# A change to a kernel

A Trainium2 kernel in raw Bass. Each change is traced through the code before it is run; then its result is given, and at the end why.

## The inputs

The reference program's inputs, by name, type and shape:

~~~text
x: float32 [8, 256, 128]
ctx_1024: float32 [8, 256, 128]
g_xattn: float32 [1]
g_ffn: float32 [1]
L0_xattn_Wq: float32 [128, 128]
L0_xattn_bq: float32 [128]
L0_xattn_Wk: float32 [128, 128]
L0_xattn_bk: float32 [128]
L0_xattn_Wv: float32 [128, 128]
L0_xattn_bv: float32 [128]
L0_xattn_Wo: float32 [128, 128]
L0_xattn_bo: float32 [128]
L0_ffn_wg: float32 [128, 8]
L0_ffn_W: float32 [8, 128, 128]
L0_ffn_b: float32 [8, 128]
~~~

## The kernel

This version passes the check below.

~~~python
from contextlib import ExitStack
import concourse.bass as bass
from concourse import mybir
ALU = mybir.AluOpType
ACT = mybir.ActivationFunctionType
AX = mybir.AxisListType
F32 = mybir.dt.float32
BF16 = mybir.dt.bfloat16
P = 128
NB = 8
SEQ = 256
D = 128
H = 16
HD = D // H
TILES = SEQ // P
PAIRS = H // 2
HALF = PAIRS // 2
EXPERTS = 8
CAPACITY = NB * SEQ // EXPERTS
SLOTS = 6
HROWS = SLOTS * HD
QROWS = 2 * HROWS
KROWS = QROWS + 2
UNITS = 16
SCALE = float(HD) ** -0.5
EPS = 1e-5
DMA = 16
def build(nc, x, ctx_in, g_xattn, g_ffn, Wq, bq, Wk, bk, Wv, bv, Wo, bo, wg, W, b_exp, out):
    es = ExitStack()
    with es:
        def sb(name, shape, dt=F32):
            return es.enter_context(nc.sbuf_tensor(name, shape, dt))
        def bank(name):
            return es.enter_context(nc.psum_tensor(name, [P, 512], F32))
        def sem(name):
            return es.enter_context(nc.semaphore(name))
        q_scr = [nc.dram_tensor(f"q_scr{i}", (SLOTS, P, SEQ), BF16, kind="Internal").ap() for i in range(2)]
        k_scr = [nc.dram_tensor(f"k_scr{i}", (SLOTS, P, SEQ), BF16, kind="Internal").ap() for i in range(2)]
        ident = sb("ident", [P, P])
        identb = sb("identb", [P, P], BF16)
        before = sb("before", [P, P], BF16)
        ones = sb("ones", [P, P], BF16)
        rank = sb("rank", [P, TILES, EXPERTS])
        minus_half = sb("minus_half", [P, TILES])
        w_raw = sb("w_raw", [P, 4, D])
        we_raw = sb("we_raw", [P, EXPERTS, D])
        wqT = sb("wqT", [P, 2, HD, PAIRS])
        wkT = sb("wkT", [P, 2, HD, PAIRS])
        wvT = sb("wvT", [P, D])
        woT = sb("woT", [P, D])
        weT = sb("weT", [P, EXPERTS, D])
        wg_sb = sb("wg_sb", [P, EXPERTS])
        bq_col = sb("bq_col", [P, 1])
        bk_col = sb("bk_col", [P, 1])
        bv_row = sb("bv_row", [P, D])
        bo_row = sb("bo_row", [P, D])
        gbo_row = sb("gbo_row", [P, D])
        be_sb = sb("be_sb", [EXPERTS, D])
        gates = sb("gates", [P, 2])
        warm = sb("warm", [P, 1])
        tg = sb("tg", [P, 2])
        xin = [sb(f"xin{i}", [P, TILES, D]) for i in range(2)]
        cin = [sb(f"cin{i}", [P, TILES, D]) for i in range(2)]
        xres = [sb(f"xres{i}", [P, TILES, D]) for i in range(2)]
        stat1 = sb("stat1", [P, TILES, 6])
        mv1 = sb("mv1", [P, TILES, 2])
        var1 = sb("var1", [P, TILES])
        rstd1 = sb("rstd1", [P, TILES])
        xn = sb("xn", [P, TILES, D])
        frontT = [sb(f"frontT{i}", [P, 2, SEQ]) for i in range(2)]
        qk = sb("qk", [P, 2, SEQ])
        parts = sb("parts", [P, 3, 2, SEQ], BF16)
        rest = sb("rest", [P, 2, SEQ])
        qz = [sb(f"qz{i}", [P, 2, 2, HALF, SEQ], BF16) for i in range(2)]
        kst = [sb(f"kst{i}", [P, PAIRS, SEQ], BF16) for i in range(2)]
        vaug = [sb(f"vaug{i}", [P, TILES, H, 32]) for i in range(2)]
        negmax = sb("negmax", [P, 2, TILES, 2, HALF])
        mneg = sb("mneg", [P, 2, TILES, 2, 2 * HALF], BF16)
        mT = [sb(f"mT{i}", [4 * HALF, SEQ], BF16) for i in range(2)]
        probs = sb("probs", [P, UNITS, 2, SEQ])
        o_sb = sb("o_sb", [P, 2, SEQ])
        rsum = sb("rsum", [P, TILES * HALF * 2, 2])
        attn = sb("attn", [P, TILES, D])
        attnT = sb("attnT", [P, SEQ])
        x2 = [sb(f"x2_{i}", [P, TILES, D]) for i in range(2)]
        stat2 = sb("stat2", [P, TILES, 6])
        mv2 = sb("mv2", [P, TILES, 2])
        var2 = sb("var2", [P, TILES])
        rstd2 = sb("rstd2", [P, TILES])
        x2n = sb("x2n", [P, TILES, D])
        x2T = [sb(f"x2T{i}", [P, SEQ]) for i in range(2)]
        lmax = sb("lmax", [P, TILES])
        lsub = sb("lsub", [P, TILES, EXPERTS])
        lexp = sb("lexp", [P, TILES, EXPERTS])
        lsum = sb("lsum", [P, TILES])
        lrec = sb("lrec", [P, TILES])
        score = sb("score", [P, TILES, EXPERTS])
        smax = sb("smax", [P, TILES])
        chosen = sb("chosen", [P, TILES, EXPERTS], BF16)
        counts = sb("counts", [P, EXPERTS], BF16)
        gate = sb("gate", [P, TILES])
        kept = sb("kept", [P, TILES, EXPERTS])
        share = sb("share", [P, TILES, EXPERTS])
        shareT = sb("shareT", [EXPERTS, SEQ])
        scaled = [sb(f"scaled{t}", [P, EXPERTS, D]) for t in range(TILES)]
        fold4, fold2, fold1 = sb("fold4", [P, 4, D]), sb("fold2", [P, 2, D]), sb("fold1", [P, D])
        tail4, tail2, tail1 = sb("tail4", [P, 4, D]), sb("tail2", [P, 2, D]), sb("tail1", [P, 1, D])
        base = sb("base", [P, TILES, D])
        res = sb("res", [P, NB * TILES, D])
        peak_ps = [bank("peak_ps0"), bank("peak_ps1")]
        st_ps = [bank("st_ps0"), bank("st_ps1")]
        o_ps = bank("o_ps")
        front_ps = bank("front_ps")
        post_ps = bank("post_ps")
        y_ps = bank("y_ps")
        front_b = front_ps[:, :].bitcast(BF16)
        x_in, c_in = [sem("x_in0"), sem("x_in1")], [sem("c_in0"), sem("c_in1")]
        xr_in = sem("xr_in")
        split_out = sem("split_out")
        stack_in = [sem("stack_in0"), sem("stack_in1")]
        max_in = [sem("max_in0"), sem("max_in1")]
        stored = sem("stored")
        var1_ready, rstd1_ready, xn_ready = sem("var1_ready"), sem("rstd1_ready"), sem("xn_ready")
        frontT_mm, frontT_ready = sem("frontT_mm"), sem("frontT_ready")
        qk_mm, qk_ready = sem("qk_mm"), sem("qk_ready")
        part1_ready, rest_ready = sem("part1_ready"), sem("rest_ready")
        part2_ready, part3_ready = sem("part2_ready"), sem("part3_ready")
        v_mm, v_ready = sem("v_mm"), sem("v_ready")
        peak_mm, peak_read = sem("peak_mm"), sem("peak_read")
        hi_ready, mneg_ready = sem("hi_ready"), sem("mneg_ready")
        mT_mm, mT_ready = sem("mT_mm"), sem("mT_ready")
        st_mm, exp_ready = sem("st_mm"), sem("exp_ready")
        pv_mm = sem("pv_mm")
        o_ready, oT_mm, rsum_ready, attn_ready = sem("o_ready"), sem("oT_mm"), sem("rsum_ready"), sem("attn_ready")
        attnT_mm, attnT_ready, proj_mm = sem("attnT_mm"), sem("attnT_ready"), sem("proj_mm")
        xres_ready, x2_ready = sem("xres_ready"), sem("x2_ready")
        var2_ready, rstd2_ready, x2n_ready = sem("var2_ready"), sem("rstd2_ready"), sem("x2n_ready")
        x2T_mm, x2T_ready, logit_mm = sem("x2T_mm"), sem("x2T_ready"), sem("logit_mm")
        lsub_ready, lexp_ready, chosen_ready = sem("lsub_ready"), sem("lexp_ready"), sem("chosen_ready")
        gate_ready, loc_mm, kept_ready, share_ready = sem("gate_ready"), sem("loc_mm"), sem("kept_ready"), sem("share_ready")
        shareT_mm, shareT_ready = sem("shareT_mm"), sem("shareT_ready")
        bias_mm, base_ready, y_mm, scaled_ready = sem("bias_mm"), sem("base_ready"), sem("y_mm"), sem("scaled_ready")
        folded = sem("folded")
        res_ready = sem("res_ready")
        stat1_done, mv1_done = sem("stat1_done"), sem("mv1_done")
        stat2_done, mv2_done = sem("stat2_done"), sem("mv2_done")
        lmax_done, score_done, smax_done = sem("lmax_done"), sem("score_done"), sem("smax_done")
        lsum_done, lrec_done, counts_done = sem("lsum_done"), sem("lrec_done"), sem("counts_done")
        tail = sem("tail")
        wqk_in, wvo_in, we_in, small_in = sem("wqk_in"), sem("wvo_in"), sem("we_in"), sem("small_in")
        bias_in = sem("bias_in")
        ident_ready, const_ready, cleared, framed = sem("ident_ready"), sem("const_ready"), sem("cleared"), sem("framed")
        drawn = sem("drawn")
        wT_mm, wT_ready, weT_mm, weT_ready, tg_ready, gbo_ready = (
            sem("wT_mm"), sem("wT_ready"), sem("weT_mm"), sem("weT_ready"), sem("tg_ready"), sem("gbo_ready"))
        def wait(eng, s, batch, k=1, per=1, unit=1):
            if isinstance(batch, int):
                count = min(batch * per + k, NB * per)
                if count > 0:
                    eng.wait_ge(s, count * unit)
            else:
                eng.wait_ge(s, batch * (per * unit) + k * unit)
        def live(batch):
            return not isinstance(batch, int) or 0 <= batch < NB
        def front_in_step(n):
            return live(n + 2) and not (isinstance(n, int) and n == -1)
        def y_bank(batch, r):
            return (peak_ps + st_ps)[r] if isinstance(batch, int) and batch >= NB - 2 else y_ps
        def rows(ap, tile):
            return ap[:, bass.ds(tile, TILES), :]
        def tile_of(eng, batch):
            return batch * TILES if isinstance(batch, int) else eng.snap(batch * TILES)
        def steps(eng, step):
            for n in range(-2, 2):
                step(n, n % 2, n // 2)
            with eng.Fori(1, NB // 2 - 1) as two:
                step(two * 2, 0, two)
                step(two * 2 + 1, 1, two)
            for n in range(NB - 2, NB + 2):
                step(n, n % 2, n // 2)
        block = es.enter_context(nc.Block())
        @block.sync
        def _(sp):
            x_rows = x.rearrange("b (t p) d -> p (b t) d", p=P)
            c_rows = ctx_in.rearrange("b (t p) d -> p (b t) d", p=P)
            def load_first():
                sp.dma_start(xin[0][:], rows(x_rows, 0)).then_inc(x_in[0], DMA)
                sp.dma_start(cin[0][:], rows(c_rows, 0)).then_inc(c_in[0], DMA)
                for col, vector in ((bq_col, bq), (bk_col, bk)):
                    sp.dma_start(col[:], vector.rearrange("(p r d) -> r d p", r=2, d=HD),
                                 allow_slow_non_contiguous=True).then_inc(bias_in, DMA)
                sp.dma_start(xin[1][:], rows(x_rows, TILES)).then_inc(x_in[1], DMA)
                sp.dma_start(cin[1][:], rows(c_rows, TILES)).then_inc(c_in[1], DMA)
                sp.dma_start(w_raw[:, 2], Wv).then_inc(wvo_in, DMA)
                sp.dma_start(w_raw[:, 3], Wo).then_inc(wvo_in, DMA)
                sp.dma_start(we_raw[:], W.rearrange("e f h -> f e h")).then_inc(we_in, DMA)
                sp.dma_start(gates[:, 0:1], g_xattn.unsqueeze(0).broadcast_to([P, 1])).then_inc(small_in, DMA)
                sp.dma_start(gates[:, 1:2], g_ffn.unsqueeze(0).broadcast_to([P, 1])).then_inc(small_in, DMA)
                sp.dma_start(bv_row[:], bv.unsqueeze(0).broadcast_to([P, D])).then_inc(small_in, DMA)
                sp.dma_start(bo_row[:], bo.unsqueeze(0).broadcast_to([P, D])).then_inc(small_in, DMA)
                sp.dma_start(wg_sb[:], wg).then_inc(small_in, DMA)
                sp.dma_start(be_sb[:], b_exp).then_inc(small_in, DMA)
            def load_stack(batch, par, half):
                wait(sp, st_mm, batch - 2, UNITS // 2 * (half + 1), UNITS)
                wait(sp, split_out, batch, 6, 6, DMA)
                if isinstance(batch, int) and batch < 2:
                    sp.wait_ge(cleared, 4)
                pairs = slice(half * HALF, (half + 1) * HALF)
                for r in range(2):
                    for dst, scr in ((kst[par][r * HROWS:(r + 1) * HROWS, pairs, :], k_scr[par]),
                                     (qz[par][r * HROWS:(r + 1) * HROWS, half, r, :, :], q_scr[par])):
                        src = scr.rearrange("s (r d p) q -> r s d p q", r=2, d=HD)[r, :, :, pairs, :]
                        sp.dma_start(dst, src.rearrange("s d p q -> s d (p q)")).then_inc(stack_in[half], DMA)
            def load_max(batch, par, half):
                wait(sp, mT_ready, batch, half + 1, 2)
                sp.dma_start(qz[par][QROWS:KROWS, half].rearrange("a r p q -> a (r p) q"),
                             mT[half][:]).then_inc(max_in[half], DMA)
            def step(n, cur, two):
                nxt = 1 - cur
                front_tile, attend_tile = tile_of(sp, n + 2), tile_of(sp, n)
                if isinstance(n, int) and n == -2:
                    load_first()
                elif live(n + 2) and not (isinstance(n, int) and n == -1):
                    wait(sp, xn_ready, n)
                    sp.dma_start(xin[cur][:], rows(x_rows, front_tile)).then_inc(x_in[cur], DMA)
                    wait(sp, frontT_mm, n)
                    sp.dma_start(cin[cur][:], rows(c_rows, front_tile)).then_inc(c_in[cur], DMA)
                if live(n + 1):
                    load_stack(n + 1, nxt, 1)
                if live(n):
                    wait(sp, x2_ready, n - 2)
                    wait(sp, xres_ready, n - 1)
                    sp.dma_start(xres[cur][:], rows(x_rows, attend_tile)).then_inc(xr_in, DMA)
                    load_max(n, cur, 1)
                if live(n + 2):
                    for part, ready, q_slots, k_slots in (
                            (0, part1_ready, slice(0, 3), slice(1, 6, 2)),
                            (1, part2_ready, slice(3, 5), slice(2, 5, 2)),
                            (2, part3_ready, slice(5, 6), slice(0, 1))):
                        wait(sp, ready, n + 2)
                        for t, scr, slots in ((0, q_scr[cur], q_slots), (1, k_scr[cur], k_slots)):
                            dst = scr[slots].rearrange("s z q -> z s q")
                            src = parts[:, part, t, :].unsqueeze(1).broadcast_to(list(dst.shape))
                            sp.dma_start(dst, src).then_inc(split_out, DMA)
                if live(n + 1):
                    load_max(n + 1, nxt, 0)
                if live(n + 2):
                    load_stack(n + 2, cur, 0)
            steps(sp, step)
        @block.gpsimd
        def _(pool):
            nc.gpsimd.memset(ident[:], 0.0).then_inc(drawn, 1)
            pool.wait_ge(drawn, 1)
            nc.gpsimd.affine_select(out=ident[:], in_=ident[:], compare_op=ALU.not_equal, fill=1.0, base=0,
                                    pattern=[[-1, P]], channel_multiplier=1).then_inc(ident_ready, 1)
            nc.gpsimd.memset(minus_half[:], -0.5).then_inc(ident_ready, 1)
            for i in range(2):
                nc.gpsimd.memset(kst[i][:], 1.0).then_inc(cleared, 1)
            nc.gpsimd.memset(ones[:], 1.0).then_inc(drawn, 1)
            pool.wait_ge(ident_ready, 2)
            nc.gpsimd.tensor_copy(identb[:], ident[:]).then_inc(const_ready, 1)
            pool.wait_ge(drawn, 2)
            nc.gpsimd.affine_select(out=before[:], in_=ones[:], compare_op=ALU.is_gt, fill=0.0, base=0,
                                    pattern=[[1, P]], channel_multiplier=-1).then_inc(const_ready, 1)
            for e in range(EXPERTS):
                nc.gpsimd.memset(rank[:, :, e:e + 1], float(EXPERTS - e)).then_inc(const_ready, 1)
            def split(batch):
                wait(pool, part1_ready, batch)
                wait(pool, part2_ready, batch - 1)
                nc.gpsimd.tensor_tensor(rest[:], qk[:], parts[:, 0], ALU.subtract).then_inc(rest_ready, 1)
                wait(pool, part2_ready, batch)
                wait(pool, split_out, batch - 1, 6, 6, DMA)
                nc.gpsimd.tensor_tensor(parts[:, 2], rest[:], parts[:, 1], ALU.subtract).then_inc(part3_ready, 1)
            def fold(batch, t):
                parts_of = (scaled[t], fold4, fold2, fold1)
                for i in range(3):
                    if i == 0:
                        wait(pool, scaled_ready, batch, 2 * t + 2, 4)
                    else:
                        wait(pool, folded, batch, 3 * t + i, 6)
                    k = 4 >> i
                    dst = parts_of[i + 1][:] if k > 1 else fold1[:].unsqueeze(1)
                    nc.gpsimd.tensor_tensor(dst, parts_of[i][:, 0:k], parts_of[i][:, k:2 * k], ALU.add).then_inc(folded, 1)
                wait(pool, base_ready, batch)
                wait(pool, folded, batch, 3 * t + 3, 6)
                nc.gpsimd.tensor_tensor(rows(res[:], batch * TILES)[:, t], fold1[:], base[:, t], ALU.add).then_inc(res_ready, 1)
            def step(n, cur, two):
                nxt = 1 - cur
                if live(n + 2):
                    wait(pool, var1_ready, n + 2)
                    nc.gpsimd.tensor_tensor(rstd1[:], var1[:], minus_half[:], ALU.pow).then_inc(rstd1_ready, 1)
                if live(n - 1):
                    wait(pool, xr_in, n - 1, 1, 1, DMA)
                    if isinstance(n, int):
                        pool.wait_ge(gbo_ready, 1)
                    nc.gpsimd.tensor_tensor(xres[nxt][:], xres[nxt][:],
                                            gbo_row[:].unsqueeze(1).broadcast_to([P, TILES, D]),
                                            ALU.add).then_inc(xres_ready, 1)
                if live(n + 2):
                    split(n + 2)
                if live(n - 1):
                    wait(pool, var2_ready, n - 1)
                    nc.gpsimd.tensor_tensor(rstd2[:], var2[:], minus_half[:], ALU.pow).then_inc(rstd2_ready, 1)
                if live(n - 2):
                    fold(n - 2, 0)
                    if not (isinstance(n, int) and n == NB + 1):
                        fold(n - 2, 1)
            steps(pool, step)
        @block.scalar
        def _(act):
            act.dma_start(w_raw[:, 0], Wq).then_inc(wqk_in, DMA)
            act.dma_start(w_raw[:, 1], Wk).then_inc(wqk_in, DMA)
            o_rows = out.rearrange("b (t p) d -> p (b t) d", p=P)
            act.wait_ge(ident_ready, 1)
            nc.scalar.activation(warm[:], ident[:, 0:1], ACT.Exp)
            act.wait_ge(wT_mm, 2)
            nc.scalar.copy(wqT[:], front_ps[:, 0:D].rearrange("z (p r d) -> z r d p", r=2, d=HD)).then_inc(wT_ready, 1)
            nc.scalar.copy(wkT[:], front_ps[:, D:2 * D].rearrange("z (p r d) -> z r d p", r=2, d=HD)).then_inc(wT_ready, 1)
            act.wait_ge(bias_in, 2 * DMA)
            def late_setup():
                act.wait_ge(wT_mm, 4)
                nc.scalar.copy(wvT[:], post_ps[:, 0:D]).then_inc(wT_ready, 1)
                nc.scalar.copy(woT[:], post_ps[:, D:2 * D]).then_inc(wT_ready, 1)
                for half in range(2):
                    act.wait_ge(weT_mm, half + 1)
                    nc.scalar.copy(weT[:, 4 * half:4 * half + 4, :], st_ps[half][:]).then_inc(weT_ready, 1)
                act.wait_ge(small_in, 6 * DMA)
                nc.scalar.activation(tg[:], gates[:], ACT.Tanh).then_inc(tg_ready, 1)
            def copy_max(batch, half):
                wait(act, mT_mm, batch, half + 1, 2)
                wait(act, max_in[half], batch - 1, 1, 1, DMA)
                nc.scalar.copy(mT[half][:], front_b[0:4 * HALF, 0:SEQ]).then_inc(mT_ready, 1)
            def copy_front(batch, par):
                wait(act, frontT_mm, batch)
                nc.scalar.copy(frontT[par][:], front_ps[:]).then_inc(frontT_ready, 1)
            def copy_qk(batch):
                wait(act, qk_mm, batch)
                wait(act, rest_ready, batch - 1)
                for t, bias in ((0, bq_col), (1, bk_col)):
                    last = nc.scalar.activation(qk[:, t], front_ps[:, t * SEQ:(t + 1) * SEQ], ACT.Identity,
                                                bias=bias[:, 0:1])
                last.then_inc(qk_ready, 1)
                first_part(batch)
            def first_part(batch):
                wait(act, qk_ready, batch)
                wait(act, split_out, batch - 1, 6, 6, DMA)
                nc.scalar.copy(parts[:, 0], qk[:]).then_inc(part1_ready, 1)
            def scale(batch, r):
                t, first = r // 2, 4 * (r % 2)
                wait(act, y_mm, batch, r + 1, 4)
                for i in range(4):
                    last = nc.scalar.activation(scaled[t][:, first + i], y_bank(batch, r)[:, i * D:(i + 1) * D], ACT.Copy,
                                                scale=share[:, t, first + i:first + i + 1])
                last.then_inc(scaled_ready, 1)
            def step(n, cur, two):
                nxt = 1 - cur
                expert_tile = tile_of(act, n - 2)
                if isinstance(n, int) and n == -1:
                    copy_front(1, 1)
                    copy_qk(1)
                for s in range(UNITS):
                    if live(n):
                        wait(act, st_mm, n, s + 1, UNITS)
                        wait(act, pv_mm, n - 1, s // 4 + 1, 4)
                        nc.scalar.activation(probs[:, s], st_ps[s % 2][:], ACT.Exp,
                                             scale=SCALE).then_inc(exp_ready, 1)
                    if s == 2 and live(n):
                        copy_max(n, 1)
                    if s == 1 and live(n - 1):
                        wait(act, pv_mm, n - 1, 4, 4)
                        wait(act, oT_mm, n - 2)
                        nc.scalar.copy(o_sb[:], o_ps[:]).then_inc(o_ready, 1)
                    if s == 3 and live(n - 2):
                        wait(act, shareT_mm, n - 2)
                        nc.scalar.copy(shareT[:], y_ps[0:EXPERTS, 0:SEQ]).then_inc(shareT_ready, 1)
                    if s == 4 and front_in_step(n):
                        copy_front(n + 2, cur)
                    if s == 6 and live(n - 1):
                        wait(act, attnT_mm, n - 1)
                        nc.scalar.copy(attnT[:], post_ps[:, 0:SEQ]).then_inc(attnT_ready, 1)
                    if s == 6 and front_in_step(n):
                        copy_qk(n + 2)
                    if s in (7, 9, 11, 13) and live(n - 2):
                        r = (7, 9, 11, 13).index(s)
                        if not (isinstance(n, int) and n == NB + 1 and r >= 2):
                            scale(n - 2, r)
                    if s == 9 and live(n + 1):
                        copy_max(n + 1, 0)
                    if s == 11 and live(n - 1):
                        wait(act, x2T_mm, n - 1)
                        nc.scalar.copy(x2T[nxt][:], post_ps[:, 0:SEQ]).then_inc(x2T_ready, 1)
                    if s == 15 and live(n - 1):
                        wait(act, lsub_ready, n - 1)
                        nc.scalar.activation(lexp[:], lsub[:], ACT.Exp).then_inc(lexp_ready, 1)
                if live(n - 2):
                    wait(act, res_ready, n - 2, 2, 2)
                    act.dma_start(rows(o_rows, expert_tile), rows(res[:], expert_tile)).then_inc(stored, DMA)
                if isinstance(n, int) and n == -2:
                    late_setup()
            steps(act, step)
            act.wait_ge(stored, NB * DMA)
        @block.vector
        def _(dve):
            def peak(batch, s):
                half, p, r = s // 8, (s % 8) // 2, s % 2
                wait(dve, peak_mm, batch, s + 1, UNITS)
                nc.vector.tensor_reduce(negmax[:, half, :, r, p], peak_ps[s % 2][:].rearrange("z (t k) -> z t k", t=TILES),
                                        axis=AX.X, op=ALU.max, negate=True).then_inc(peak_read, 1)
            def split_max(batch, half):
                src = negmax[:, half].rearrange("z t r p -> z t (r p)")
                wait(dve, peak_read, batch, 8 * (half + 1), UNITS)
                nc.vector.tensor_copy(mneg[:, half, :, 0, :], src).then_inc(hi_ready, 1)
                wait(dve, hi_ready, batch, half + 1, 2)
                nc.vector.tensor_tensor(mneg[:, half, :, 1, :], src, mneg[:, half, :, 0, :],
                                        ALU.subtract).then_inc(mneg_ready, 1)
            def statistics(src, stat, stat_done):
                for t in range(TILES):
                    last = nc.vector.bn_stats(stat[:, t], src[:, t])
                last.then_inc(stat_done, 1)
            def variance(batch, stat, mv, var, mv_done, var_ready):
                for t in range(TILES):
                    last = nc.vector.bn_aggr(mv[:, t], stat[:, t])
                last.then_inc(mv_done, 1)
                wait(dve, mv_done, batch)
                nc.vector.tensor_scalar(var[:], mv[:, :, 1], EPS, None, ALU.add).then_inc(var_ready, 1)
            def norm(dst, src, mv, rstd, ready):
                for t in range(TILES):
                    last = nc.vector.tensor_scalar(dst[:, t], src[:, t], mv[:, t, 0:1], rstd[:, t:t + 1],
                                                   ALU.subtract, ALU.mult)
                last.then_inc(ready, 1)
            def front_norm(batch, par):
                wait(dve, rstd1_ready, batch)
                wait(dve, frontT_mm, batch - 1)
                norm(xn, xin[par], mv1, rstd1, xn_ready)
            def second_part(batch):
                wait(dve, rest_ready, batch)
                nc.vector.tensor_copy(parts[:, 1], rest[:]).then_inc(part2_ready, 1)
            def place_v(batch, par):
                wait(dve, v_mm, batch)
                wait(dve, pv_mm, batch - 2, 4, 4)
                if isinstance(batch, int) and batch == 0:
                    dve.wait_ge(small_in, 6 * DMA)
                for t in range(TILES):
                    dst = vaug[par][:, t].rearrange("z (p r) c -> z p (r c)", r=2)
                    for r in range(2):
                        last = nc.vector.tensor_tensor(
                            dst[:, :, r * (32 + HD):r * (32 + HD) + HD],
                            front_ps[:, t * D:(t + 1) * D].rearrange("z (p r d) -> z r p d", r=2, d=HD)[:, r],
                            bv_row[:].rearrange("z (p r d) -> z r p d", r=2, d=HD)[:, r], ALU.add)
                last.then_inc(v_ready, 1)
            def normalise(batch):
                wait(dve, oT_mm, batch)
                oT = post_ps[:].rearrange("z (g c) -> z g c", c=32)
                nc.vector.reciprocal(rsum[:], oT[:, :, 2 * HD:2 * HD + 2]).then_inc(rsum_ready, 1)
                wait(dve, rsum_ready, batch)
                wait(dve, attnT_mm, batch - 1)
                nc.vector.tensor_tensor(
                    attn[:].rearrange("z t (g r d) -> z (t g) r d", r=2, d=HD),
                    oT[:, :, 0:2 * HD].rearrange("z g (r d) -> z g r d", r=2),
                    rsum[:].unsqueeze(3).broadcast_to([P, TILES * PAIRS, 2, HD]), ALU.mult).then_inc(attn_ready, 1)
            def residual(batch, par):
                wait(dve, proj_mm, batch)
                wait(dve, xres_ready, batch)
                nc.vector.scalar_tensor_tensor(x2[par][:].rearrange("z t d -> z (t d)"), post_ps[:, 0:SEQ], tg[:, 0:1],
                                               xres[par][:].rearrange("z t d -> z (t d)"),
                                               ALU.mult, ALU.add).then_inc(x2_ready, 1)
                wait(dve, x2_ready, batch)
                statistics(x2[par], stat2, stat2_done)
            def choose(batch):
                wait(dve, logit_mm, batch)
                logits = post_ps[:, 0:TILES * EXPERTS].rearrange("z (t e) -> z t e", t=TILES)
                nc.vector.tensor_reduce(lmax[:], logits, axis=AX.X, op=ALU.max).then_inc(lmax_done, 1)
                wait(dve, lmax_done, batch)
                nc.vector.tensor_tensor(lsub[:], logits, lmax[:].unsqueeze(2).broadcast_to([P, TILES, EXPERTS]),
                                        ALU.subtract).then_inc(lsub_ready, 1)
                wait(dve, lsub_ready, batch)
                nc.vector.scalar_tensor_tensor(score[:], lsub[:], 0.0, rank[:], ALU.is_ge, ALU.mult).then_inc(score_done, 1)
                wait(dve, score_done, batch)
                nc.vector.tensor_reduce(smax[:], score[:], axis=AX.X, op=ALU.max).then_inc(smax_done, 1)
                wait(dve, smax_done, batch)
                nc.vector.tensor_tensor(chosen[:], score[:], smax[:].unsqueeze(2).broadcast_to([P, TILES, EXPERTS]),
                                        ALU.is_equal).then_inc(chosen_ready, 1)
            def weigh(batch):
                wait(dve, lexp_ready, batch)
                nc.vector.tensor_reduce(lsum[:], lexp[:], axis=AX.X, op=ALU.add).then_inc(lsum_done, 1)
                wait(dve, lsum_done, batch)
                nc.vector.reciprocal(lrec[:], lsum[:]).then_inc(lrec_done, 1)
                wait(dve, lrec_done, batch)
                nc.vector.tensor_scalar(gate[:], lrec[:], tg[:, 1:2], None, ALU.mult).then_inc(gate_ready, 1)
            def keep(batch, par):
                wait(dve, loc_mm, batch)
                loc = post_ps[:, 0:TILES * EXPERTS].rearrange("z (t e) -> z t e", t=TILES)
                nc.vector.scalar_tensor_tensor(kept[:], loc, float(CAPACITY), chosen[:],
                                               ALU.is_lt, ALU.mult).then_inc(kept_ready, 1)
                nc.vector.tensor_tensor(counts[:], counts[:], chosen[:, 0], ALU.add).then_inc(counts_done, 1)
                wait(dve, kept_ready, batch)
                wait(dve, gate_ready, batch)
                nc.vector.tensor_tensor(share[:], kept[:], gate[:].unsqueeze(2).broadcast_to([P, TILES, EXPERTS]),
                                        ALU.mult).then_inc(share_ready, 1)
                wait(dve, counts_done, batch, 1, TILES)
                nc.vector.tensor_tensor(counts[:], counts[:], chosen[:, 1], ALU.add).then_inc(counts_done, 1)
            def take_base(batch, par):
                wait(dve, bias_mm, batch)
                if isinstance(batch, int):
                    wait(dve, res_ready, batch - 1, 2, 2)
                nc.vector.tensor_tensor(base[:].rearrange("z t d -> z (t d)"), y_ps[:, 0:SEQ],
                                        x2[par][:].rearrange("z t d -> z (t d)"), ALU.add).then_inc(base_ready, 1)
            def clear():
                for i in range(2):
                    nc.vector.memset(qz[i][:].rearrange("z h r p q -> z (h r p q)").bitcast(mybir.dt.uint32), 0).then_inc(cleared, 1)
                    nc.vector.memset(vaug[i][:], 0.0).then_inc(framed, 1)
                nc.vector.memset(counts[:], 0.0)
                dve.wait_ge(framed, 2)
                for i in range(2):
                    frame = vaug[i][:].rearrange("z t (p r) c -> z t p (r c)", r=2)
                    for r in range(2):
                        column = r * 32 + 2 * HD + r
                        nc.vector.memset(frame[:, :, :, column:column + 1], 1.0)
            def first_norm():
                dve.wait_ge(x_in[1], DMA)
                statistics(xin[1], stat1, stat1_done)
                wait(dve, stat1_done, 1)
                variance(1, stat1, mv1, var1, mv1_done, var1_ready)
                front_norm(1, 1)
                second_part(1)
            def last_tile():
                batch, t = NB - 1, 1
                for r in (2, 3):
                    first = 4 * (r % 2)
                    wait(dve, y_mm, batch, r + 1, 4)
                    wait(dve, folded, batch - 1, 4, 6)
                    nc.vector.tensor_tensor(scaled[t][:, first:first + 4],
                                            y_bank(batch, r)[:].rearrange("z (e d) -> z e d", e=4),
                                            share[:, t, first:first + 4].unsqueeze(2).broadcast_to([P, 4, D]),
                                            ALU.mult).then_inc(tail, 1)
                steps_of = ((tail4, scaled[t][:, 0:4], scaled[t][:, 4:8]), (tail2, tail4[:, 0:2], tail4[:, 2:4]),
                            (tail1, tail2[:, 0:1], tail2[:, 1:2]))
                for i, (dst, a, b) in enumerate(steps_of):
                    dve.wait_ge(tail, 2 + i)
                    nc.vector.tensor_tensor(dst[:], a, b, ALU.add).then_inc(tail, 1)
                dve.wait_ge(tail, 5)
                wait(dve, base_ready, batch)
                nc.vector.tensor_tensor(rows(res[:], batch * TILES)[:, t], tail1[:, 0], base[:, t],
                                        ALU.add).then_inc(res_ready, 1)
            def gated_bias():
                dve.wait_ge(small_in, 6 * DMA)
                dve.wait_ge(tg_ready, 1)
                nc.vector.tensor_scalar(gbo_row[:], bo_row[:], tg[:, 0:1], None, ALU.mult).then_inc(gbo_ready, 1)
            def step(n, cur, two):
                nxt = 1 - cur
                if isinstance(n, int) and n == -1:
                    first_norm()
                for s in range(UNITS):
                    if s == 10 and live(n - 1):
                        wait(dve, stat2_done, n - 1)
                    if s == 2 and front_in_step(n):
                        wait(dve, stat1_done, n + 2)
                    if live(n + 1):
                        peak(n + 1, s)
                    if s == 0 and live(n - 2):
                        weigh(n - 2)
                    if s == 0 and front_in_step(n):
                        wait(dve, x_in[cur], two + 1, 1, 1, DMA)
                        statistics(xin[cur], stat1, stat1_done)
                    if s == 1 and live(n - 2):
                        keep(n - 2, cur)
                    if s == 2 and front_in_step(n):
                        variance(n + 2, stat1, mv1, var1, mv1_done, var1_ready)
                    if s == 2 and live(n):
                        split_max(n, 1)
                    if s == 3 and front_in_step(n):
                        front_norm(n + 2, cur)
                        if isinstance(n, int) and n == -2:
                            clear()
                    if s == 3 and live(n - 1):
                        normalise(n - 1)
                    if s == 5 and live(n - 2):
                        take_base(n - 2, cur)
                    if s == 7 and live(n + 1):
                        split_max(n + 1, 0)
                    if s == 8 and live(n - 1):
                        residual(n - 1, nxt)
                    if s == 8 and front_in_step(n):
                        second_part(n + 2)
                    if s == 10 and live(n - 1):
                        variance(n - 1, stat2, mv2, var2, mv2_done, var2_ready)
                    if s == 11 and live(n - 1):
                        wait(dve, rstd2_ready, n - 1)
                        wait(dve, x2T_mm, n - 2)
                        norm(x2n, x2[nxt], mv2, rstd2, x2n_ready)
                    if s == 12 and live(n + 1):
                        place_v(n + 1, nxt)
                    if s == 13 and live(n - 1):
                        choose(n - 1)
                if isinstance(n, int) and n == NB + 1:
                    last_tile()
                if isinstance(n, int) and n == -2:
                    gated_bias()
            steps(dve, step)
        @block.tensor
        def _(pe):
            def turn_weights(pairs, ready):
                for dst, src in pairs:
                    last = nc.tensor.transpose(dst, src, ident[:])
                last.then_inc(ready, 1)
            pe.wait_ge(ident_ready, 1)
            pe.wait_ge(wqk_in, 2 * DMA)
            turn_weights([(front_ps[:, 0:D], w_raw[:, 0])], wT_mm)
            turn_weights([(front_ps[:, D:2 * D], w_raw[:, 1])], wT_mm)
            pe.wait_ge(wT_ready, 2)
            def late_setup():
                pe.wait_ge(wvo_in, 2 * DMA)
                turn_weights([(post_ps[:, 0:D], w_raw[:, 2])], wT_mm)
                turn_weights([(post_ps[:, D:2 * D], w_raw[:, 3])], wT_mm)
                pe.wait_ge(we_in, DMA)
                for half in range(2):
                    turn_weights([(st_ps[half][:, i * D:(i + 1) * D], we_raw[:, 4 * half + i]) for i in range(4)], weT_mm)
            def peak(batch, par, s):
                half, p, r = s // 8, s // 2, s % 2
                if s % 8 == 0:
                    wait(pe, stack_in[half], batch, 4, 4, DMA)
                wait(pe, peak_read, batch, s - 1, UNITS)
                for t in range(TILES):
                    last = nc.tensor.matmul(peak_ps[s % 2][:, t * SEQ:(t + 1) * SEQ],
                                            qz[par][0:QROWS, half, r, p % HALF, t * P:(t + 1) * P], kst[par][0:QROWS, p, :],
                                            start=True, stop=True)
                last.then_inc(peak_mm, 1)
            def scores(batch, par, s):
                half, t, g = s // 8, (s % 8) // 4, s % 4
                p = half * HALF + g
                if s % 8 == 0:
                    wait(pe, max_in[half], batch, 1, 1, DMA)
                wait(pe, exp_ready, batch, s - 1, UNITS)
                nc.tensor.matmul(st_ps[s % 2][:], kst[par][0:KROWS, p, t * P:(t + 1) * P], qz[par][0:KROWS, half, :, g, :],
                                 start=True, stop=True).then_inc(st_mm, 1)
            def values(batch, par, quarter):
                half, t = quarter // 2, quarter % 2
                wait(pe, exp_ready, batch, 4 * quarter + 4, UNITS)
                if quarter == 0:
                    wait(pe, v_ready, batch)
                    wait(pe, o_ready, batch - 1)
                for r in range(2):
                    for g in range(4):
                        last = nc.tensor.matmul(o_ps[32 * g:32 * g + 32, half * SEQ:(half + 1) * SEQ],
                                                vaug[par][:, t, 2 * (half * HALF + g) + r, :],
                                                probs[:, 4 * quarter + g, r, :],
                                                start=(t == 0 and r == 0), stop=(t == 1 and r == 1))
                last.then_inc(pv_mm, 1)
            def turn_max(batch, half):
                if half == 0:
                    wait(pe, qk_ready, batch + 1)
                else:
                    wait(pe, v_ready, batch)
                wait(pe, mneg_ready, batch, half + 1, 2)
                for t in range(TILES):
                    last = nc.tensor.transpose(front_b[0:4 * HALF, t * P:(t + 1) * P],
                                               mneg[:, half, t].rearrange("z a h -> z (a h)"), identb[:])
                last.then_inc(mT_mm, 1)
            def turn_front(batch, par, two):
                if isinstance(batch, int) and batch == 1:
                    wait(pe, qk_ready, 0)
                wait(pe, mT_ready, batch - 2, 2, 2)
                wait(pe, xn_ready, batch)
                wait(pe, c_in[par], two, 1, 1, DMA)
                for i, src in ((0, xn), (1, cin[par])):
                    for t in range(TILES):
                        last = nc.tensor.transpose(front_ps[:, i * SEQ + t * P:i * SEQ + (t + 1) * P], src[:, t], ident[:])
                last.then_inc(frontT_mm, 1)
            def project_qk(batch, par):
                wait(pe, frontT_ready, batch)
                for i, w in ((0, wqT), (1, wkT)):
                    last = nc.tensor.matmul(front_ps[:, i * SEQ:(i + 1) * SEQ], w[:].rearrange("z r d p -> z (r d p)"),
                                            frontT[par][:, i], start=True, stop=True)
                last.then_inc(qk_mm, 1)
            def project_v(batch, par):
                if isinstance(batch, int) and batch == 0:
                    pe.wait_ge(wT_ready, 4)
                wait(pe, mT_ready, batch, 1, 2)
                for t in range(TILES):
                    last = nc.tensor.matmul(front_ps[:, t * D:(t + 1) * D], frontT[par][:, 1, t * P:(t + 1) * P], wvT[:],
                                            start=True, stop=True)
                last.then_inc(v_mm, 1)
            def turn_o(batch):
                wait(pe, o_ready, batch)
                wait(pe, kept_ready, batch - 1)
                for t in range(TILES):
                    for half in range(2):
                        last = nc.tensor.transpose(post_ps[:, (t * 2 + half) * P:(t * 2 + half + 1) * P],
                                                   o_sb[:, half, t * P:(t + 1) * P], ident[:])
                last.then_inc(oT_mm, 1)
            def turn_attn(batch):
                wait(pe, attn_ready, batch)
                for t in range(TILES):
                    last = nc.tensor.transpose(post_ps[:, t * P:(t + 1) * P], attn[:, t], ident[:])
                last.then_inc(attnT_mm, 1)
            def project_o(batch):
                wait(pe, attnT_ready, batch)
                for t in range(TILES):
                    last = nc.tensor.matmul(post_ps[:, t * D:(t + 1) * D], attnT[:, t * P:(t + 1) * P], woT[:],
                                            start=True, stop=True)
                last.then_inc(proj_mm, 1)
            def turn_x2(batch):
                wait(pe, x2n_ready, batch)
                for t in range(TILES):
                    last = nc.tensor.transpose(post_ps[:, t * P:(t + 1) * P], x2n[:, t], ident[:])
                last.then_inc(x2T_mm, 1)
            def route(batch, par):
                wait(pe, x2T_ready, batch)
                for t in range(TILES):
                    last = nc.tensor.matmul(post_ps[:, t * EXPERTS:(t + 1) * EXPERTS], x2T[par][:, t * P:(t + 1) * P],
                                            wg_sb[:], start=True, stop=True)
                last.then_inc(logit_mm, 1)
            def locate(batch):
                wait(pe, chosen_ready, batch)
                for t in range(TILES):
                    dst = post_ps[:, t * EXPERTS:(t + 1) * EXPERTS]
                    nc.tensor.matmul(dst, before[:], chosen[:, t], start=True, stop=False)
                    if t == 1:
                        nc.tensor.matmul(dst, ones[:], chosen[:, 0], start=False, stop=False)
                    last = nc.tensor.matmul(dst, ones[:], counts[:], start=False, stop=True)
                last.then_inc(loc_mm, 1)
            def turn_share(batch):
                wait(pe, share_ready, batch)
                for t in range(TILES):
                    last = nc.tensor.transpose(y_ps[0:EXPERTS, t * P:(t + 1) * P], share[:, t], ident[:])
                last.then_inc(shareT_mm, 1)
            def expert_bias(batch):
                wait(pe, shareT_ready, batch)
                for t in range(TILES):
                    last = nc.tensor.matmul(y_ps[:, t * D:(t + 1) * D], shareT[:, t * P:(t + 1) * P], be_sb[:],
                                            start=True, stop=True)
                last.then_inc(bias_mm, 1)
            def expert(batch, par, r):
                t, first = r // 2, 4 * (r % 2)
                if isinstance(batch, int) and batch == NB - 1:
                    wait(pe, x2T_ready, batch)
                    wait(pe, scaled_ready, batch - 1, r + 1, 4)
                elif isinstance(batch, int) and batch == NB - 2:
                    wait(pe, peak_read, NB - 1, UNITS, UNITS)
                    wait(pe, exp_ready, NB - 1, UNITS, UNITS)
                elif r == 0:
                    wait(pe, base_ready, batch)
                else:
                    wait(pe, scaled_ready, batch, r, 4)
                nc.tensor.matmul(y_bank(batch, r)[:], x2T[par][:, t * P:(t + 1) * P],
                                 weT[:, first:first + 4].rearrange("z e d -> z (e d)"), start=True, stop=True).then_inc(y_mm, 1)
            def step(n, cur, two):
                nxt = 1 - cur
                if isinstance(n, int) and n == 0:
                    pe.wait_ge(weT_ready, 2)
                if isinstance(n, int) and n == -1:
                    turn_front(1, 1, 0)
                    project_qk(1, 1)
                for s in range(UNITS):
                    if live(n + 1):
                        peak(n + 1, nxt, s)
                    if live(n):
                        scores(n, cur, s)
                    if s == 0 and live(n - 2):
                        locate(n - 2)
                    if s == 2 and live(n):
                        turn_max(n, 1)
                    if s == 1 and live(n - 1):
                        values(n - 1, nxt, 3)
                    if s in (5, 10, 14) and live(n):
                        values(n, cur, (5, 10, 14).index(s))
                    if s == 3 and live(n - 2):
                        turn_share(n - 2)
                    if s == 3 and live(n - 1):
                        turn_o(n - 1)
                    if s == 4 and front_in_step(n):
                        turn_front(n + 2, cur, two + 1)
                    if s == 5 and live(n - 2):
                        expert_bias(n - 2)
                    if s == 6 and live(n - 1):
                        turn_attn(n - 1)
                    if s == 6 and front_in_step(n):
                        project_qk(n + 2, cur)
                    if s == 8 and live(n - 1):
                        project_o(n - 1)
                    if s in (7, 9, 11, 13) and live(n - 2) and not (isinstance(n, int) and n == NB + 1):
                        expert(n - 2, cur, (7, 9, 11, 13).index(s))
                    if s == 9 and live(n + 1):
                        if isinstance(n, int) and n == -1:
                            pe.wait_ge(const_ready, 10)
                            pe.wait_ge(small_in, 6 * DMA)
                        turn_max(n + 1, 0)
                    if s == 11 and live(n - 1):
                        turn_x2(n - 1)
                    if s == 12 and live(n + 1):
                        project_v(n + 1, nxt)
                    if s == 13 and live(n - 1):
                        route(n - 1, nxt)
                if isinstance(n, int) and n == NB:
                    for r in range(4):
                        expert(n - 1, nxt, r)
                if isinstance(n, int) and n == -2:
                    late_setup()
            steps(pe, step)
_INS = ['x', 'ctx_1024', 'g_xattn', 'g_ffn', 'L0_xattn_Wq', 'L0_xattn_bq', 'L0_xattn_Wk', 'L0_xattn_bk',
        'L0_xattn_Wv', 'L0_xattn_bv', 'L0_xattn_Wo', 'L0_xattn_bo', 'L0_ffn_wg', 'L0_ffn_W', 'L0_ffn_b']
def kernel(**inputs):
    import numpy as _np
    import concourse.bacc as _bacc
    from concourse.bass_utils import run_bass_kernel_spmd as _run
    nc = _bacc.Bacc("TRN2", target_bir_lowering=False, num_devices=1)
    arrays, args = {}, []
    for name in _INS:
        a = _np.ascontiguousarray(inputs[name])
        arrays[f"in_{name}"] = a
        args.append(nc.dram_tensor(f"in_{name}", a.shape, mybir.dt.from_np(a.dtype), kind="ExternalInput").ap())
    o = nc.dram_tensor("out_0", (NB, SEQ, D), F32, kind="ExternalOutput").ap()
    build(nc, *args, o)
    r = _run(nc, [arrays], core_ids=[0])
    return r.results[0]["out_0"]
~~~

## The check

Each version is built for the chip and then run in the instruction-level simulator with its race detector on. The run must end, and the outputs must be finite and agree with the reference within bounds. A version can fail by a data race, a semaphore race, a deadlock, NaN or inf, wrong values, a read of memory that it has not written, or a refusal by the build. The simulator fills memory that was never written with NaN and refuses most reads of bytes that still belong to an earlier tile. The race detector takes semaphore waits and drains, with what follows from them, as order. Queue order serves between TensorE's matmuls and transposes, except in the row-tile case below; on another engine it does not order a compute instruction's write after an earlier compute instruction's read, whatever the distance. It also counts as data races, when nothing orders them, two engines on one PSUM bank and 32-partition quadrant, reads included; two matmuls from different row tiles of one tiling mode into one bank and quadrant; and two Pool instructions in which different Q7 cores both read or both write the same 16 partitions, the cores being counted from each operand's start partition. A wait on an engine's compute instruction covers its earlier compute instructions. Most reads of SBUF or PSUM bytes last written under another tensor's name are refused, padding included.

## Change 1, to the kernel above

~~~diff
--- before.py
+++ after.py
@@ -249,6 +249,7 @@
             steps(sp, step)
         @block.gpsimd
         def _(pool):
+            o_rows = out.rearrange("b (t p) d -> p (b t) d", p=P)
             nc.gpsimd.memset(ident[:], 0.0).then_inc(drawn, 1)
             pool.wait_ge(drawn, 1)
             nc.gpsimd.affine_select(out=ident[:], in_=ident[:], compare_op=ALU.not_equal, fill=1.0, base=0,
@@ -286,6 +287,7 @@
                 nc.gpsimd.tensor_tensor(rows(res[:], batch * TILES)[:, t], fold1[:], base[:, t], ALU.add).then_inc(res_ready, 1)
             def step(n, cur, two):
                 nxt = 1 - cur
+                expert_tile = tile_of(pool, n - 2)
                 if live(n + 2):
                     wait(pool, var1_ready, n + 2)
                     nc.gpsimd.tensor_tensor(rstd1[:], var1[:], minus_half[:], ALU.pow).then_inc(rstd1_ready, 1)
@@ -305,12 +307,14 @@
                     fold(n - 2, 0)
                     if not (isinstance(n, int) and n == NB + 1):
                         fold(n - 2, 1)
+                    wait(pool, res_ready, n - 2, 2, 2)
+                    pool.dma_start(rows(o_rows, expert_tile), rows(res[:], expert_tile)).then_inc(stored, DMA)
             steps(pool, step)
+            pool.wait_ge(stored, NB * DMA)
         @block.scalar
         def _(act):
             act.dma_start(w_raw[:, 0], Wq).then_inc(wqk_in, DMA)
             act.dma_start(w_raw[:, 1], Wk).then_inc(wqk_in, DMA)
-            o_rows = out.rearrange("b (t p) d -> p (b t) d", p=P)
             act.wait_ge(ident_ready, 1)
             nc.scalar.activation(warm[:], ident[:, 0:1], ACT.Exp)
             act.wait_ge(wT_mm, 2)
@@ -348,13 +352,14 @@
             def scale(batch, r):
                 t, first = r // 2, 4 * (r % 2)
                 wait(act, y_mm, batch, r + 1, 4)
+                if isinstance(batch, int):
+                    wait(act, folded, batch - 1, 3 * t + 1, 6)
                 for i in range(4):
                     last = nc.scalar.activation(scaled[t][:, first + i], y_bank(batch, r)[:, i * D:(i + 1) * D], ACT.Copy,
                                                 scale=share[:, t, first + i:first + i + 1])
                 last.then_inc(scaled_ready, 1)
             def step(n, cur, two):
                 nxt = 1 - cur
-                expert_tile = tile_of(act, n - 2)
                 if isinstance(n, int) and n == -1:
                     copy_front(1, 1)
                     copy_qk(1)
@@ -392,13 +397,9 @@
                     if s == 15 and live(n - 1):
                         wait(act, lsub_ready, n - 1)
                         nc.scalar.activation(lexp[:], lsub[:], ACT.Exp).then_inc(lexp_ready, 1)
-                if live(n - 2):
-                    wait(act, res_ready, n - 2, 2, 2)
-                    act.dma_start(rows(o_rows, expert_tile), rows(res[:], expert_tile)).then_inc(stored, DMA)
                 if isinstance(n, int) and n == -2:
                     late_setup()
             steps(act, step)
-            act.wait_ge(stored, NB * DMA)
         @block.vector
         def _(dve):
             def peak(batch, s):
~~~

### Trace

1. Hunks in order.
 - Pool gains `o_rows`.
 - Pool's `step` gains `expert_tile = tile_of(pool, n - 2)`.
 - Pool gains `wait(pool, res_ready, n - 2, 2, 2)`, the output DMA from `res` with `stored` += 16, and a final `pool.wait_ge(stored, NB * DMA)`.
 - Act loses `o_rows`.
 - `scale` gains a `folded` wait, only for integer `batch`.
 - Act loses `expert_tile`, the `res_ready` wait, the output DMA and the final `stored` wait.

2. Is the moved DMA legal? It copies fp32 SBUF to fp32 DRAM, without cast or transpose. The Trainium skill's DMA page lets GpSimd issue plain copies by software descriptors. Each partition moves two 512-byte runs, 256 runs in all, so descriptor volume is small. `tile_of` snaps a Pool register; the loop starts at `two`=1, so n-2 is 0 to 3. For n=-2..1 the value is a negative Python integer, used only under `live(n - 2)`. The operand is legal.

3. Does the DMA read finished bytes? For batch 0 Pool waits `res_ready` >= 2, after both folds. For batch 3 it waits 8. For batch 7 it waits 16: Pool supplies the 15th through `fold(7, 0)`, DVE the other through `last_tile`. Neither can be missing at 16, whichever comes first. No wait asks for 15, and DVE's increment in `last_tile` follows its own wait for 14 in `take_base(7)`, so the two incrementers make no ambiguous wait. Each batch has its own slice of `res`, so a pending DMA conflicts with no later write.

4. `stored` is now raised by Pool DMAs only, eight times 16 = 128, and read once at 128. That closes both completion and mixed ownership.

5. The removed Act wait had a second job. At the end of step n it covered `fold(n-2)`, so `scaled` could be overwritten in step n+1. In the `Fori`, `batch` is not an integer and the new wait is absent. Is `scaled[t]` there overwritten while Pool still reads it?
 Take n=3, `scale(1, 0)` at s=7; the prior reader is `fold(0, 0)`, in Pool step 2. Pool step 3 begins with the `rstd1` write for batch 5, incrementing `rstd1_ready`, after both folds in Pool's program. DVE `front_norm(5)` waits on it, then raises `xn_ready`. PE `turn_front(5)` waits on `xn_ready`, raises `frontT_mm`. Act `copy_front(5)` at s=4 waits on `frontT_mm`, before s=7. The check says a wait on an engine's compute instruction covers its earlier compute instructions, so the Pool reads are covered for both tiles. At n=2 there is no prior fold. At n=5 the front batch is 7, still live. All trips n=2..5 are covered.

6. Steps 6 to 9 have no front work, but `batch` is 4 to 7 and an integer.
 - `scale(4, 0)` waits `folded` >= 3*6+1 = 19, the first fold of batch 3, tile 0.
 - `scale(4, 2)` waits 22, the first fold of tile 1.
 - `scale(7, 0)` waits 37.
 - For batch 7, r=2 and 3 go to DVE, whose `wait(dve, folded, batch - 1, 4, 6)` asks 40.
 Pool alone increments `folded`, in order, so each threshold names the right read. The same fold waited for Act's previous `scaled_ready`, so write-after-write is closed too.

7. Can the new waits close a cycle? At step n Act needs `fold(n-3)`, whose `scaled_ready` comes from Act step n-1. Pool step n-1 needs only signals of step n-1 before it. In the last step Pool waits for DVE `last_tile`, which needs `folded` of batch 6, `y_mm` and `base_ready`, none requiring Pool's last DMA. No cycle appears.

8. Which other Act accesses leaned on the removed wait?
 - `shareT`, `attnT`, `x2T` and `frontT` copies wait for PE transposes issued after the last PE reads.
 - `qk` waits `rest_ready` of the previous batch, which followed `part1_ready`, covering Act's own read.
 - `parts[:, 0]` also waits `split_out`.
 - `lexp` waits `lsub_ready`, which DVE issues at s=13, after `weigh` at s=0.
 - DVE's rewrite of `share` follows `lexp_ready`, which Act issues at s=15, after its scales; PE's reuse of `y_ps` follows `share_ready`.
 None needs `res_ready`.

9. Pool's own `fold1` rewrite for tile 1 waits `folded` 5, whose incrementer comes after the tile-0 add reading `fold1`. `base` is guarded on DVE by `rstd1_ready` in the loop and by the `res_ready` wait outside. Neither used Act.

10. Forecast: no fault was found. The riskiest access is the loop's `scaled` write without a direct fold wait; `wait(act, frontT_mm, batch)` in `copy_front` closes it through `rstd1_ready`. A pass is expected, the residue being dynamic-offset DMA handling on Pool.

Verdict before the run: it passes the check (chance of passing: 88 in 100).

### Result

The version passed the check.

## Why change 1 passed

A near version failed with a data race:

~~~text
RaceCondition: Single-core race (core 0)
WRITE(scaled0) without proper synchronization with prior op READ(scaled0) which is Pool instruction #105, but this WRITE is only synchronized with Pool instructions through #104.
Prior Instruction I-595 :  PL TensorTensor wait:S[scaled_ready]>=22 out=[dt.float32@fold4_set:[[512, 128], [1, 512]]] in=[dt.float32@scaled0_set:[[1024, 128], [1, 512]], dt.float32@scaled0_set+512:[[1024, 128], [1, 512]]] op=AluOpType.add  update:S[folded]++1
[cut]
~~~

From that version to this one:

~~~diff
--- before.py
+++ after.py
@@ -353,4 +353,6 @@
                 t, first = r // 2, 4 * (r % 2)
                 wait(act, y_mm, batch, r + 1, 4)
+                if isinstance(batch, int):
+                    wait(act, folded, batch - 1, 3 * t + 1, 6)
                 for i in range(4):
                     last = nc.scalar.activation(scaled[t][:, first + i], y_bank(batch, r)[:, i * D:(i + 1) * D], ACT.Copy,
~~~

The easiest place to break is Act's overwrite of `scaled[0]` in `scale(6, 0)`, at n=8. Moving the output DMA took Act's `res_ready` wait with it, and that wait had covered the folds.

Elsewhere other chains stand in:
- In the loop (n=2 to 5), `copy_front` waits `frontT_mm`, which leads back through `xn_ready` and `rstd1_ready` to a Pool instruction issued after the previous folds.
- For batches 4 and 5, `take_base` waits `res_ready`, and `expert` at r=0 waits `base_ready`.

For batch 6, `expert` takes the `NB - 2` branch. It waits only `peak_read` and `exp_ready`, so `y_mm` says nothing of `fold(5, 0)`.

The message names that read: `S[scaled_ready]>=22` is 5*4+2, the first fold of batch 5, tile 0. The WRITE's batch is not printed; it is likely `scale(6, 0)`. It was covered only through Pool #104, one short of #105.

The added `wait(act, folded, batch - 1, 3 * t + 1, 6)` asks for 31 there, which is that fold's own increment. The deciding rule, from the check and the message, is that a write needs a wait covering an earlier read on another engine. Without the new line, batch 7 would likely be exposed too (not run).

On a chip. No chip run of this version is shown, and a pass in the simulator leaves that open.

The trace in hindsight. The forecast was right. Step 5 found the removed wait's second job and closed the loop through `frontT_mm`. Step 6 closed the unrolled tail with the new wait; its 19, 22, 37 and 40 recount correctly.

Step 6 did not single out batch 6, where the `NB - 2` branch of `expert` drops `base_ready` and makes the wait indispensable, and step 10 ranked the loop as the riskier place. The near run shows the tail was.

The pass settles, for this checker, the doubt about the dynamic-offset DMA on Pool and the deadlock question of step 7.

To carry over. When a wait-and-DMA pair moves to another engine, list the buffers the old wait also protected and trace each later write, separately for the loop and for unrolled end batches whose branches use other waits.
